# Edge-and-text fusion transformer block: attention plus ternary squared-ReLU FFN

A Trainium2 kernel in raw Bass, and a series of changes to it. Each change is traced through the code, then its result is given.

The kernel takes 32 images, turns each into edge tokens on GpSimd and ScalarE, joins them with 77 text tokens, and runs layer norm, attention with a distance bias, a projection and a ternary feed-forward layer. Each engine walks the same `iterations`: a few unrolled steps, a hardware loop, then more unrolled steps, each cut into 16 slots on TensorE, VectorE and ScalarE, with image `it+1` being prepared while image `it` is in attention and `it-1` and `it-2` are being finished. The sync engine issues all DMAs; TensorE writes PSUM, and VectorE and ScalarE empty it. Eight PSUM tensors are allocated, and the `bank` tensors rotate through the names in `USES`, with `filled` and `drained` counts computed by `bank_uses_before`. All order between engines comes from explicit semaphores, whose thresholds inside the iterations are formulas in `it`.

## The inputs

The reference program's inputs, by name, type and shape:

~~~text
x: float32 [32, 1, 256, 256]
txt: float32 [32, 77, 256]
L0_attn_W_qkv: float32 [768, 256]
L0_attn_b_qkv: float32 [768]
L0_attn_W_out: float32 [256, 256]
L0_attn_b_out: float32 [256]
L0_ffn_fast_b: float32 [16, 16]
L0_ffn_w_fc: float32 [1024, 256]
L0_ffn_w_proj: float32 [256, 1024]
L0_ffn_u: float32 [1024, 16]
L0_ffn_v: float32 [16, 256]
L0_ffn_gate: float32 []
~~~

## The kernel

This version passes the check below.

~~~python
from contextlib import ExitStack
import numpy as np
import concourse.bass as bass
from concourse import mybir
F32 = mybir.dt.float32
BF16 = mybir.dt.bfloat16
F32R = mybir.dt.float32r
I32 = mybir.dt.int32
ALU = mybir.AluOpType
ACT = mybir.ActivationFunctionType
AX = mybir.AxisListType
B, IMG, TXT, D = 32, 256, 77, 256
S = IMG + TXT
P = 128
ROWS = [P, P, S - 2 * P]
NT = len(ROWS)
SP3 = NT * P
H, HD = 16, 16
HID, RANK = 1024, 16
NC = D // P
NM = HID // P
HALF = H // 2
EPS = 1e-5
Q_PARTS = [0, 0, 1, 1, 0, 2]
K_PARTS = [0, 1, 0, 1, 2, 0]
KAUG = HD * len(Q_PARTS)
RING = 8
NQ = 2 * NC
SE = S + 1
BW = S + 2 * P
QK_SLOTS = {6: (0,), 8: (1, 2), 9: (3,)}
FFN_SLOTS = {9: (0, 1), 10: (2, 3), 12: (4, 5), 13: (6, 7)}
SQUARE_SLOTS = {10: 0, 11: 2, 13: 4, 14: 6}
Y_SLOTS = {0: 0, 1: 1, 2: 2}
USES = [
    ("otok2", "prev"), ("y0", "late"), ("y1", "late"), ("y2", "late"),
    ("otok3", "prev"), ("v0", "own"), ("v1", "own"), ("v2", "own"),
    ("xt0", "next"), ("xt1", "next"), ("ont0", "prev"), ("ont1", "prev"),
    ("qk0", "next"), ("proj0", "prev"), ("proj1", "prev"),
    ("otok0", "own"), ("x2t0", "prev"), ("x2t1", "prev"), ("qk1", "next"), ("qk2", "next"),
    ("qk3", "next"), ("ffn0", "prev"), ("ffn1", "prev"), ("ffn2", "prev"), ("ffn3", "prev"),
    ("otok1", "own"), ("ffn4", "prev"), ("ffn5", "prev"), ("ffn6", "prev"), ("ffn7", "prev"),
]
BANKS = 2
BANK_OF = {name: i % BANKS for i, (name, _) in enumerate(USES)}
assert len(USES) % BANKS == 0
SETUP_BANKS = [((n + 1) % BANKS, (n + 1) // BANKS) for n in range(9)]
LOOP_FIRST, LOOP_END = 2, B - 2
def parts_of(it):
    if not isinstance(it, int):
        return ("own", "prev", "late", "next", "load")
    here = (("own", 0 <= it < B), ("prev", 1 <= it <= B), ("late", 2 <= it <= B + 1), ("next", it < B - 1),
            ("load", it < B - 2))
    return tuple(p for p, on in here if on)
def uses_in(k, it, before=None):
    n = 0
    for name, part in USES:
        if name == before:
            break
        n += BANK_OF[name] == k and part in parts_of(it)
    return n
def bank_uses_before(name, it):
    k = BANK_OF[name]
    whole = it if isinstance(it, int) else LOOP_FIRST
    n = (10 + BANKS - 1 - k) // BANKS + sum(uses_in(k, i) for i in range(-1, whole)) + uses_in(k, it, before=name)
    return n if isinstance(it, int) else (it - LOOP_FIRST) * uses_in(k, it) + n
def early_fusion_kernel(nc, x, txt, wqkvT, bqk, q_scale, bv, woT, bo, fast_bT, w_fc, w_proj, uT, v, gate, out):
    ctx = ExitStack()
    with ctx:
        def sb(name, shape, dt=F32):
            return ctx.enter_context(nc.sbuf_tensor(name, shape, dt))
        def psum(name):
            return ctx.enter_context(nc.psum_tensor(name, [P, 512], F32))
        def sem(name):
            return ctx.enter_context(nc.semaphore(name))
        def pair(name, shape):
            return [sb(f"{name}_{part}", shape, F32R) for part in ("high", "low")]
        wqkv = pair("wqkv", [P, NC, 3 * D])
        wo = pair("wo", [P, NC, D])
        w1T = pair("w1T", [P, NC, HID])
        w2T = sb("w2T", [P, NM, D], F32R)
        scale2_bc = sb("scale2_bc", [P, D])
        qscale_sb = sb("qscale_sb", [P, NC])
        bqk_sb = sb("bqk_sb", [P, NQ])
        bias_bc = sb("bias_bc", [P, 2, D])
        ident = sb("ident", [P, P])
        dist = sb("dist", [P, BW])
        mhalf = sb("mhalf", [P, NT])
        imgA = sb("imgA", [P, 2, IMG + 1])
        imgB = sb("imgB", [P, 2, IMG + 1])
        edges = sb("edges", [P, 2, 2, IMG])
        h_new = sb("h_new", [P, NT, D])
        h_bias = sb("h_bias", [P, NT, D])
        h_old = sb("h_old", [P, NT, D])
        stats = sb("stats", [P, 2, NT, 6])
        moments = sb("moments", [P, 2, NT, 2])
        var_eps = sb("var_eps", [P, 2, NT])
        rstd = sb("rstd", [P, 2, NT])
        xn = sb("xn", [P, NT, D])
        xT = pair("xT", [P, NC, SP3])
        qk = sb("qk", [P, NQ, S])
        qk_parts = sb("qk_parts", [P, 3, NQ, S], BF16)
        q_aug = sb("q_aug", [KAUG, H, S], BF16)
        k_aug = sb("k_aug", [KAUG, H, S], BF16)
        v_sb = sb("v_sb", [P, NT, H, 32])
        nscore = sb("nscore", [P, 2, NT, S])
        nmax = sb("nmax", [P, 2, NT])
        probs = sb("probs", [P, 2, NT, S])
        probsT = sb("probsT", [P, RING, NT, S])
        oT = sb("oT", [P, SP3])
        recip = sb("recip", [P, NT, 4])
        o_norm = sb("o_norm", [P, NT, D])
        o_normT = pair("o_normT", [P, NC, SP3])
        h_mid = sb("h_mid", [P, NT, D])
        x2 = sb("x2", [P, NT, D])
        x2T = pair("x2T", [P, NC, SP3])
        relu_T = sb("relu_T", [P, 4, S])
        act_T = pair("act_T", [P, NM, S])
        y_sb = x2
        flat = probsT[:, :, :, :].rearrange("p r t s -> p (r t s)")
        w1_nat = flat[:, 0:NM * D].rearrange("p (m d) -> p m d", m=NM)
        w2_nat = flat[:, NM * D:2 * NM * D].rearrange("p (c m) -> p c m", c=NC)
        t_pos = flat[:, 2 * NM * D:3 * NM * D]
        wqkv_raw = flat[:, 3 * NM * D:3 * NM * D + NC * 3 * D].rearrange("p (c n) -> p c n", c=NC)
        wo_raw = nscore[:, :, :, :].rearrange("p r t s -> p (r t s)")[:, 2 * BW:2 * BW + NC * D] \
            .rearrange("p (c n) -> p c n", c=NC)
        t_neg = qk[:, :, :].rearrange("p j s -> p (j s)")[:, 0:HID]
        scale2_cols = [relu_T[:, c, 0:P] for c in range(NC)]
        dist_i = nscore[:, :, :, :].rearrange("p r t s -> p (r t s)")[:, 0:BW].bitcast(I32)
        dist_f = nscore[:, :, :, :].rearrange("p r t s -> p (r t s)")[:, BW:2 * BW]
        low_uT = probs[0:RANK, :, :, :].rearrange("p r t s -> p (r t s)")[:, 0:HID]
        low_v = xn[0:RANK, 0, :]
        low_bT = xn[0:RANK, 1, 0:RANK]
        low_bv = xn[0:RANK, 2, :]
        gate_bc = recip[:, 0, 0:1]
        bias_row = y_sb[0:1, :, :].rearrange("p t d -> p (t d)")[:, 0:2 * D + 1]
        scale1 = sb("scale1", [P, NM])
        half1 = sb("half1", [P, 2, NM])
        scale2 = sb("scale2", [P, NC])
        half2 = sb("half2", [P, 2, NC])
        score_ps = [psum(f"score_ps{t}") for t in range(NT)]
        turn_ps = [psum("turn_ps0"), psum("turn_ps1")]
        o_ps = psum("o_ps")
        bank = [psum(f"bank{k}") for k in range(BANKS)]
        waits_met = sem("waits_met")
        weights_loaded = sem("weights_loaded")
        pool_step = sem("pool_step")
        consts_ready = sem("consts_ready")
        rows_ready = sem("rows_ready")
        dve_step = sem("dve_step")
        low_filled = sem("low_filled")
        low_ready = sem("low_ready")
        bias_scaled = sem("bias_scaled")
        scale2_ready = sem("scale2_ready")
        filled = [sem(f"bank_filled{k}") for k in range(BANKS)]
        drained = [sem(f"bank_drained{k}") for k in range(BANKS)]
        tokens_loaded = sem("tokens_loaded")
        edges_ready = sem("edges_ready")
        edges_abs = sem("edges_abs")
        edges_sum = sem("edges_sum")
        tokens_ready = sem("tokens_ready")
        stats_done = [sem("stats1_done"), sem("stats2_done")]
        moments_done = [sem("moments1_done"), sem("moments2_done")]
        eps_added = [sem("eps1_added"), sem("eps2_added")]
        rstd_ready = [sem("rstd1_ready"), sem("rstd2_ready")]
        xn_ready = sem("xn_ready")
        x2_ready = sem("x2_ready")
        h_bias_ready = sem("h_bias_ready")
        h_old_loaded = sem("h_old_loaded")
        xT_high = sem("xT_high")
        high_ready = sem("high_ready")
        rest_ready = sem("rest_ready")
        middle_ready = sem("middle_ready")
        low_part_ready = sem("low_part_ready")
        aug_loaded = [sem("aug_loaded0"), sem("aug_loaded1")]
        scores_ready = sem("scores_ready")
        scores_taken = sem("scores_taken")
        probs_ready = sem("probs_ready")
        turned = [sem("turned0"), sem("turned1")]
        turned_taken = [sem("turned_taken0"), sem("turned_taken1")]
        o_ready = sem("o_ready")
        o_taken = sem("o_taken")
        recip_ready = sem("recip_ready")
        o_normT_high = sem("o_normT_high")
        x2T_high = sem("x2T_high")
        squared = sem("squared")
        square_high = sem("square_high")
        y_summed = sem("y_summed")
        squares_ready = sem("squares_ready")
        stored = sem("stored")
        def fill_wait(eng, name, it):
            n = bank_uses_before(name, it)
            if not (isinstance(n, int) and n == 0):
                eng.wait_ge(drained[BANK_OF[name]], n)
        def take_wait(eng, name, it):
            eng.wait_ge(filled[BANK_OF[name]], bank_uses_before(name, it) + 1)
        def wait_alone(eng, semaphore, value):
            eng.wait_ge(semaphore, value)
            if not isinstance(value, int):
                eng.sem_inc(waits_met, 1)
        def step_taken(eng, name, it):
            wait_alone(eng, drained[BANK_OF[name]], bank_uses_before(name, it) + 1)
        def rows(t):
            return ROWS[t]
        def slope(h):
            return float(np.power(np.float32(2.0), np.float32(-8.0 * h / H)))
        def lagged(b, s, lag):
            if s >= lag:
                return b, s - lag
            if isinstance(b, int) and b == 0:
                return None
            return b - 1, s - lag + H
        def turn(b, h, u):
            m = NT * h + u
            return m % 2, b * (NT * H // 2) + m // 2 + 1
        def iterations(eng, body):
            for it in range(-1, LOOP_FIRST):
                body(it)
            with eng.Fori(LOOP_FIRST, LOOP_END) as it:
                body(it)
            for it in range(LOOP_END, B + 2):
                body(it)
        def has(part, it):
            return part in parts_of(it)
        block = ctx.enter_context(nc.Block())
        @block.sync
        def _(sp):
            loads = [
                (wqkv_raw, wqkvT.rearrange("(c p) n -> p c n", p=P)),
                (wo_raw, woT.rearrange("(c p) n -> p c n", p=P)),
                (bqk_sb[:, :], bqk), (qscale_sb[:, :], q_scale),
                (w1_nat, w_fc.rearrange("(m p) d -> p m d", p=P)),
                (w2_nat, w_proj.rearrange("(c p) m -> p c m", p=P)),
                (low_uT, uT), (low_v, v), (low_bT, fast_bT),
                (bias_row[:, 0:D], bv), (bias_row[:, D:2 * D], bo), (bias_row[:, 2 * D:2 * D + 1], gate),
            ]
            sp.sem_inc(stored, 32)
            for dst, src in loads:
                sp.dma_start(dst, src).then_inc(weights_loaded, 16)
            sp.wait_ge(consts_ready, 1)
            def load_tokens(n):
                img = x[n, 0]
                sp.dma_start(imgA[:, :, 0:IMG], img.rearrange("(t p) c -> p t c", p=P)).then_inc(tokens_loaded, 16)
                sp.dma_start(imgB[:, 0, 0:IMG], img[1:P + 1, :]).then_inc(tokens_loaded, 16)
                sp.dma_start(imgB[0:112, 1, 0:IMG], img[P + 1:P + 113, :]).then_inc(tokens_loaded, 16)
                sp.dma_start(imgB[112:127, 1, 0:IMG], img[P + 113:IMG, :]).then_inc(tokens_loaded, 16)
                sp.dma_start(h_new[0:TXT, 2, :], txt[n]).then_inc(tokens_loaded, 16)
            def load_aug(half):
                for aug, parts, block_ in ((q_aug, Q_PARTS, half), (k_aug, K_PARTS, 2 + half)):
                    for i, part in enumerate(parts):
                        sp.dma_start(aug[HD * i:HD * (i + 1), HALF * half:HALF * (half + 1), :],
                                     qk_parts[:, part, block_, :]).then_inc(aug_loaded[half], 16)
            def body(it):
                if isinstance(it, int) and it == -1:
                    load_tokens(0)
                if has("late", it):
                    wait_alone(sp, y_summed, it - 1)
                    sp.dma_start(out[it - 2, 0:2 * P, :].rearrange("(t p) d -> p t d", p=P),
                                 y_sb[:, 0:2, :]).then_inc(stored, 16)
                    sp.dma_start(out[it - 2, 2 * P:S, :], y_sb[0:TXT, 2, :]).then_inc(stored, 16)
                if has("own", it):
                    wait_alone(sp, h_bias_ready, it + 1)
                    if has("prev", it):
                        step_taken(sp, "proj1", it)
                    sp.dma_start(h_old[:, :, :], h_bias[:, :, :]).then_inc(h_old_loaded, 16)
                if has("load", it):
                    wait_alone(sp, xn_ready, it + 2)
                    wait_alone(sp, h_bias_ready, it + 2)
                    load_tokens(it + 2)
                if has("next", it):
                    wait_alone(sp, low_part_ready, it + 2)
                    if has("own", it):
                        wait_alone(sp, scores_ready, it * (NT * H) + NT * HALF)
                    load_aug(0)
                    if has("own", it):
                        wait_alone(sp, scores_ready, it * (NT * H) + NT * H)
                    load_aug(1)
            iterations(sp, body)
            sp.wait_ge(stored, 32 * (B + 1))
        @block.gpsimd
        def _(pool):
            pool.memset(imgA[:, :, :], 0.0)
            pool.memset(imgB[:, :, :], 0.0)
            pool.memset(h_new[:, :, :], 0.0)
            pool.memset(oT[:, :], 1.0)
            pool.memset(v_sb[:, :, :, HD:HD + 1], 1.0)
            pool.memset(v_sb[:, :, :, HD + 1:32], 0.0)
            pool.memset(mhalf[:, :], -0.5).then_inc(consts_ready, 1)
            pool.memset(ident[:, :], 0.0).then_inc(pool_step, 1)
            pool.iota(dist_i, pattern=[[1, BW]], base=-2 * P, channel_multiplier=-1).then_inc(pool_step, 1)
            pool.wait_ge(pool_step, 2)
            pool.affine_select(out=ident[:, :], in_=ident[:, :], compare_op=ALU.not_equal, fill=1.0,
                               base=0, pattern=[[-1, P]], channel_multiplier=1).then_inc(consts_ready, 1)
            pool.wait_ge(weights_loaded, 16 * 12)
            pool.partition_broadcast(bias_bc[:, :, :].rearrange("p a d -> p (a d)"), bias_row[:, 0:2 * D],
                                     channels=P).then_inc(rows_ready, 1)
            pool.partition_broadcast(gate_bc, bias_row[:, 2 * D:2 * D + 1], channels=P).then_inc(rows_ready, 1)
            pool.wait_ge(rows_ready, 2)
            def make_rstd(k, n):
                wait_alone(pool, moments_done[k], n + 1)
                pool.tensor_scalar(var_eps[:, k, :], moments[:, k, :, 1], EPS, None, ALU.add).then_inc(eps_added[k], 1)
                pool.wait_ge(eps_added[k], n + 1)
                pool.tensor_tensor(rstd[:, k, :], var_eps[:, k, :], mhalf[:, :], ALU.pow).then_inc(rstd_ready[k], 1)
            def low_squares(it, chunks):
                for m in chunks:
                    pool.wait_ge(square_high, (it - 1) * 4 + m // 2 + 1)
                    pool.tensor_tensor(act_T[1][:, m:m + 2, :], relu_T[:, m % 4:m % 4 + 2, :],
                                       act_T[0][:, m:m + 2, :].bitcast(F32), ALU.subtract).then_inc(squares_ready, 1)
            def body(it):
                nxt = it + 1
                if has("next", it):
                    pool.wait_ge(tokens_loaded, nxt * 80 + 80)
                    pool.tensor_tensor(edges[:, 0, :, :], imgA[:, :, 0:IMG], imgB[:, :, 1:IMG + 1],
                                       ALU.subtract)
                    pool.tensor_tensor(edges[:, 1, :, :], imgB[:, :, 0:IMG], imgA[:, :, 1:IMG + 1],
                                       ALU.subtract).then_inc(edges_ready, 1)
                    pool.wait_ge(edges_abs, nxt + 1)
                    pool.tensor_tensor(edges[:, 0, :, :], edges[:, 0, :, :], edges[:, 1, :, :],
                                       ALU.add).then_inc(edges_sum, 1)
                    wait_alone(pool, edges_sum, nxt + 1)
                    pool.tensor_scalar(h_new[:, 0:2, :], edges[:, 0, :, :], 0.0, 1.0, ALU.max,
                                       ALU.min).then_inc(tokens_ready, 1)
                if has("late", it):
                    for t in range(NT):
                        step_taken(pool, f"y{t}", it)
                    pool.tensor_tensor(y_sb[:, :, :], y_sb[:, :, :], h_mid[:, :, :], ALU.add).then_inc(y_summed, 1)
                if has("next", it):
                    make_rstd(0, nxt)
                if has("prev", it):
                    make_rstd(1, it - 1)
                if has("next", it):
                    if has("own", it):
                        pool.wait_ge(h_old_loaded, it * 16 + 16)
                    pool.tensor_tensor(h_bias[:, :, :], h_new[:, :, :],
                                       bias_bc[:, 1:2, :].to_broadcast([P, NT, D]),
                                       ALU.add).then_inc(h_bias_ready, 1)
                    pool.wait_ge(high_ready, nxt + 1)
                    pool.tensor_tensor(qk[:, :, :], qk[:, :, :], qk_parts[:, 0, :, :],
                                       ALU.subtract).then_inc(rest_ready, 1)
                if has("prev", it):
                    low_squares(it, (0, 2))
                if has("next", it):
                    pool.wait_ge(middle_ready, nxt + 1)
                    pool.tensor_tensor(qk_parts[:, 2, :, :], qk[:, :, :], qk_parts[:, 1, :, :],
                                       ALU.subtract).then_inc(low_part_ready, 1)
                if has("prev", it):
                    low_squares(it, (4, 6))
            iterations(pool, body)
        @block.scalar
        def _(act):
            act.wait_ge(consts_ready, 2)
            def take(name, it, dst, rows_=P, **how):
                take_wait(act, name, it)
                k = BANK_OF[name]
                act.activation(dst, bank[k][0:rows_, 0:dst.shape[-1]], how.pop("func", ACT.Copy),
                               **how).then_inc(drained[k], 1)
            def take_high(name, it, dst, high):
                take_wait(act, name, it)
                act.activation(dst, bank[BANK_OF[name]][:, 0:SP3], ACT.Copy).then_inc(high, 1)
            def take_turned(b, h, u):
                k, n = turn(b, h, u)
                act.wait_ge(turned[k], n)
                act.activation(probsT[0:rows(u), h % RING, u, :], turn_ps[k][0:rows(u), 0:S],
                               ACT.Copy).then_inc(turned_taken[k], 1)
            def exps(b, h):
                for t in range(NT):
                    act.wait_ge(scores_taken, b * (NT * H) + NT * h + t + 1)
                    if t == 0 and not (isinstance(b, int) and b == 0 and h < 2):
                        two = lagged(b, h, 2)
                        for u in (1, 2):
                            k, n = turn(*two, u)
                            act.wait_ge(turned[k], n)
                    act.activation(probs[0:rows(t), h % 2, t, :], nscore[0:rows(t), h % 2, t, :], ACT.Exp,
                                   bias=nmax[0:rows(t), h % 2, t:t + 1], scale=-1.0).then_inc(probs_ready, 1)
            def body(it):
                nxt, prv = it + 1, it - 1
                for s in range(H):
                    two = lagged(it, s, 2)
                    turning = two and (has("own", it) or (s < 2 and it == B))
                    if turning:
                        b2, h2 = two
                        if not (isinstance(b2, int) and b2 == 0 and h2 < RING):
                            act.wait_ge(o_ready, b2 * 4 + h2 // 4 - 1)
                        take_turned(b2, h2, 0)
                    if s in SQUARE_SLOTS and has("prev", it):
                        m = SQUARE_SLOTS[s]
                        step_taken(act, f"ffn{m}", it)
                        step_taken(act, f"ffn{m + 1}", it)
                        two_chunks = relu_T[:, m % 4:m % 4 + 2, :]
                        act.activation(two_chunks, two_chunks, ACT.Square).then_inc(squared, 1)
                    if (one := lagged(it, s, 1)) and (has("own", it) or (s < 1 and it == B)):
                        exps(*one)
                    if s % 4 == 3 and (got := lagged(it, s, 7)) and (has("own", it) or (s == 3 and it == B)):
                        b, h = got
                        g = h // 4
                        act.wait_ge(o_ready, b * 4 + g + 1)
                        if not (isinstance(b, int) and b == 0 and g == 0):
                            pb, pg = (b, g - 1) if g else (b - 1, 3)
                            take_wait(act, f"otok{pg}", pb + 1 if pg >= 2 else pb)
                        act.activation(oT[:, 0:S], o_ps[:, 0:S], ACT.Copy).then_inc(o_taken, 1)
                    if s == 1 and has("next", it):
                        act.wait_ge(edges_ready, nxt + 1)
                        act.activation(edges[:, :, :, :], edges[:, :, :, :], ACT.Abs).then_inc(edges_abs, 1)
                    if s == 5 and has("next", it):
                        for c in range(NC):
                            take_high(f"xt{c}", it, xT[0][:, c, :], xT_high)
                    if s == 5 and has("prev", it):
                        for c in range(NC):
                            take_high(f"ont{c}", it, o_normT[0][:, c, :], o_normT_high)
                    if s == 8 and has("prev", it):
                        for c in range(NC):
                            take_high(f"x2t{c}", it, x2T[0][:, c, :], x2T_high)
                    if has("next", it):
                        for j in QK_SLOTS.get(s, ()):
                            take(f"qk{j}", it, qk[:, j, :], func=ACT.Identity, bias=bqk_sb[:, j:j + 1],
                                 scale=qscale_sb[:, j:j + 1] if j < NC else 1.0)
                    if s in FFN_SLOTS and has("prev", it):
                        m = FFN_SLOTS[s][0]
                        if not (isinstance(it, int) and it == 1 and m < 4):
                            act.wait_ge(squares_ready, (it - 1) * 4 + m // 2 - 1)
                        take(f"ffn{m}", it, relu_T[:, m % 4, :], func=ACT.Relu)
                    if turning:
                        take_turned(b2, h2, 2)
            act.wait_ge(bias_scaled, 1)
            iterations(act, body)
        @block.vector
        def _(dve):
            steps = [0]
            def step(ins):
                steps[0] += 1
                ins.then_inc(dve_step, 1)
                dve.wait_ge(dve_step, steps[0])
            dve.wait_ge(pool_step, 2)
            step(dve.tensor_copy(dist_f, dist_i))
            step(dve.tensor_scalar(dist[:, :], dist_f, -1.0, None, ALU.mult))
            step(dve.tensor_tensor(dist[:, :], dist_f, dist[:, :], ALU.min))
            def split(parts, src, where):
                step(dve.tensor_copy(parts[0][where], src))
                return dve.tensor_tensor(parts[1][where], src, parts[0][where].bitcast(F32), ALU.subtract)
            dve.wait_ge(weights_loaded, 16 * 12)
            dve.tensor_tensor(bqk_sb[:, 0:NC], bqk_sb[:, 0:NC], qscale_sb[:, :], ALU.mult).then_inc(bias_scaled, 1)
            everything = (slice(None), slice(None), slice(None))
            step(split(wqkv, wqkv_raw, everything))
            step(split(wo, wo_raw, everything))
            for w, n, width, scale, half in ((w1_nat, NM, D, scale1, half1), (w2_nat, NC, HID, scale2, half2)):
                step(dve.tensor_reduce(scale[:, :], w, AX.X, ALU.add, apply_absolute_value=True))
                step(dve.tensor_scalar(scale[:, :], scale[:, :], 1.0 / width, 1e-5, ALU.mult, ALU.max))
                dve.tensor_scalar(half[:, 0, :], scale[:, :], 0.5, None, ALU.mult)
                step(dve.tensor_scalar(half[:, 1, :], scale[:, :], -0.5, None, ALU.mult))
                pos = t_pos.rearrange("p (n w) -> p n w", n=n)
                for i in range(n):
                    neg = t_neg[:, (i % (HID // width)) * width:(i % (HID // width) + 1) * width]
                    dve.tensor_scalar(pos[:, i, :], w[:, i, :], half[:, 0, i:i + 1], None, ALU.is_gt)
                    step(dve.tensor_scalar(neg, w[:, i, :], half[:, 1, i:i + 1], None, ALU.is_lt))
                    step(dve.tensor_tensor(pos[:, i, :] if w is w1_nat else w[:, i, :], pos[:, i, :], neg,
                                           ALU.subtract))
                if w is w1_nat:
                    step(dve.tensor_tensor(pos, pos, w, ALU.subtract))
                    step(dve.tensor_tensor(w, w, pos, ALU.add))
            for c in range(NC):
                last = dve.tensor_copy(scale2_cols[c], scale2[:, c:c + 1].to_broadcast([P, P]))
            last.then_inc(scale2_ready, 1)
            dve.wait_ge(rows_ready, 2)
            dve.wait_ge(filled[0], 1)
            dve.tensor_scalar(low_bv, bank[0][0:RANK, 0:D], gate_bc[0:RANK, :], None,
                              ALU.mult).then_inc(drained[0], 1)
            for m in range(NM):
                k = m % 2
                dve.wait_ge(low_filled, m + 1)
                dve.scalar_tensor_tensor(out=w1_nat[:, m, :], in0=w1_nat[:, m, :], scalar=scale1[:, m:m + 1],
                                         in1=turn_ps[k][:, 0:D], op0=ALU.mult, op1=ALU.add).then_inc(low_ready, 1)
            for n in range(9):
                k, use = SETUP_BANKS[n]
                dve.wait_ge(filled[k], use + 1)
                if n < 4:
                    c, m = n // 2, 4 * (n % 2)
                    last = split(w1T, bank[k][:, :], (slice(None), c, slice(m * P, (m + 4) * P)))
                elif n < 8:
                    m = 2 * (n - 4)
                    last = dve.tensor_copy(w2T[:, m:m + 2, :].rearrange("p m d -> p (m d)"), bank[k][:, :])
                else:
                    last = dve.tensor_copy(scale2_bc[:, :], bank[k][:, 0:D])
                last.then_inc(drained[k], 1)
            def take(name, it, fn):
                take_wait(dve, name, it)
                k = BANK_OF[name]
                fn(bank[k]).then_inc(drained[k], 1)
            def take_low(name, it, parts, c, high, n):
                take_wait(dve, name, it)
                wait_alone(dve, high, n)
                k = BANK_OF[name]
                dve.tensor_tensor(parts[1][:, c, :], bank[k][:, 0:SP3], parts[0][:, c, :].bitcast(F32),
                                  ALU.subtract).then_inc(drained[k], 1)
            def bias_and_max(b, h, tiles):
                for t in tiles:
                    wait_alone(dve, scores_ready, b * (NT * H) + NT * h + t + 1)
                    if t == 0 and not (isinstance(b, int) and b == 0 and h < 2):
                        wait_alone(dve, probs_ready, b * (NT * H) + NT * (h - 1))
                    dve.tensor_tensor_reduce(nscore[0:rows(t), h % 2, t, :],
                                             score_ps[t][0:rows(t), 0:S],
                                             dist[0:rows(t), (2 - t) * P:(2 - t) * P + S],
                                             -slope(h), 3.0e38, ALU.add, ALU.min,
                                             nmax[0:rows(t), h % 2, t:t + 1]).then_inc(scores_taken, 1)
            def layer_norm(k, src, n):
                for t in range(NT):
                    last = dve.bn_stats(stats[:, k, t, :], src[:, t, :])
                last.then_inc(stats_done[k], 1)
                wait_alone(dve, stats_done[k], n + 1)
                for t in range(NT):
                    last = dve.bn_aggr(moments[:, k, t, :], stats[:, k, t, :])
                last.then_inc(moments_done[k], 1)
            def normalize(k, dst, src, n, ready):
                dve.wait_ge(rstd_ready[k], n + 1)
                dve.wait_ge(moments_done[k], n + 1)
                for t in range(NT):
                    last = dve.tensor_scalar(dst[:, t, :], src[:, t, :], moments[:, k, t, 0:1],
                                             rstd[:, k, t:t + 1], ALU.subtract, ALU.mult)
                last.then_inc(ready, 1)
            def head_outputs(b, g, it):
                name = f"otok{g}"
                take_wait(dve, name, it)
                k = BANK_OF[name]
                ps = bank[k][:, 0:SP3].rearrange("p (t j c) -> p t j c", t=NT, j=4)
                dve.reciprocal(recip[:, :, :], ps[:, :, :, HD]).then_inc(recip_ready, 1)
                dve.wait_ge(recip_ready, b * 4 + g + 1)
                dve.tensor_tensor(o_norm[:, :, 64 * g:64 * g + 64].rearrange("p t (j c) -> p t j c", j=4),
                                  ps[:, :, :, 0:HD],
                                  recip[:, :, :].rearrange("p t (j c) -> p t j c", c=1).to_broadcast([P, NT, 4, HD]),
                                  ALU.mult).then_inc(drained[k], 1)
            def body(it):
                nxt, prv = it + 1, it - 1
                for s in range(H):
                    if has("own", it):
                        bias_and_max(it, s, (0, 1))
                    if (two := lagged(it, s, 2)) and (has("own", it) or (s < 2 and it == B)):
                        b, h = two
                        if not (isinstance(b, int) and b == 0 and h < RING):
                            dve.wait_ge(o_ready, b * 4 + h // 4 - 1)
                        k, n = turn(b, h, 1)
                        dve.wait_ge(turned[k], n)
                        dve.tensor_copy(probsT[0:rows(1), h % RING, 1, :],
                                        turn_ps[k][0:rows(1), 0:S]).then_inc(turned_taken[k], 1)
                    if has("own", it):
                        bias_and_max(it, s, (2,))
                    if s == 0 and has("prev", it):
                        head_outputs(prv, 2, it)
                    if s == 3 and has("next", it):
                        dve.wait_ge(tokens_ready, nxt + 1)
                        layer_norm(0, h_new, nxt)
                    if s == 4:
                        if has("prev", it):
                            head_outputs(prv, 3, it)
                        if has("own", it):
                            for t in range(NT):
                                take(f"v{t}", it, lambda ps: dve.tensor_tensor(
                                    v_sb[:, t, :, 0:HD], ps[:, 0:D].rearrange("p (h c) -> p h c", h=H),
                                    bias_bc[:, 0, :].rearrange("p (h c) -> p h c", h=H), ALU.add))
                        if has("next", it):
                            normalize(0, xn, h_new, nxt, xn_ready)
                    if s == 5 and has("next", it):
                        for c in range(NC):
                            take_low(f"xt{c}", it, xT, c, xT_high, nxt * NC + c + 1)
                    if s == 5 and has("prev", it):
                        for c in range(NC):
                            take_low(f"ont{c}", it, o_normT, c, o_normT_high, prv * NC + c + 1)
                    if s == 8 and has("prev", it):
                        if has("own", it):
                            head_outputs(it, 0, it)
                        for c in range(NC):
                            take_low(f"x2t{c}", it, x2T, c, x2T_high, prv * NC + c + 1)
                    if s == 6 and has("prev", it):
                        dve.wait_ge(h_old_loaded, it * 16)
                        if has("late", it):
                            dve.wait_ge(y_summed, it - 1)
                        take("proj0", it, lambda ps: dve.tensor_tensor(
                            h_mid[:, 0:2, :].rearrange("p t d -> p (t d)"), ps[:, :],
                            h_old[:, 0:2, :].rearrange("p t d -> p (t d)"), ALU.add))
                        take("proj1", it, lambda ps: dve.tensor_tensor(h_mid[:, 2, :], ps[:, 0:D],
                                                                       h_old[:, 2, :], ALU.add))
                        step_taken(dve, "proj1", it)
                        layer_norm(1, h_mid, prv)
                    if s == 7 and has("prev", it):
                        dve.wait_ge(stored, it * 32)
                        normalize(1, x2, h_mid, prv, x2_ready)
                    if s == 8 and has("own", it) and not has("prev", it):
                        head_outputs(it, 0, it)
                    if s == 10:
                        if has("next", it):
                            for j in range(NQ):
                                step_taken(dve, f"qk{j}", it)
                            dve.tensor_copy(qk_parts[:, 0, :, :], qk[:, :, :]).then_inc(high_ready, 1)
                    if s == 12 and has("own", it):
                        head_outputs(it, 1, it)
                    if s in FFN_SLOTS and has("prev", it):
                        m = FFN_SLOTS[s][1]
                        if not (isinstance(it, int) and it == 1 and m < 4):
                            dve.wait_ge(squares_ready, (it - 1) * 4 + m // 2 - 1)
                        take(f"ffn{m}", it, lambda ps: dve.tensor_scalar(relu_T[:, m % 4, :], ps[:, 0:S], 0.0, None,
                                                                         ALU.max))
                    if s in SQUARE_SLOTS and has("prev", it):
                        m = SQUARE_SLOTS[s]
                        dve.wait_ge(squared, prv * 4 + m // 2 + 1)
                        dve.tensor_copy(act_T[0][:, m:m + 2, :], relu_T[:, m % 4:m % 4 + 2, :]).then_inc(
                            square_high, 1)
                    if s == 11 and has("next", it):
                        dve.wait_ge(rest_ready, nxt + 1)
                        dve.tensor_copy(qk_parts[:, 1, :, :], qk[:, :, :]).then_inc(middle_ready, 1)
                    if s in Y_SLOTS and has("late", it):
                        t = Y_SLOTS[s]
                        take(f"y{t}", it, lambda ps: dve.tensor_tensor(
                            y_sb[0:rows(t), t, :], ps[0:rows(t), 0:D], scale2_bc[0:rows(t), :], ALU.mult))
            iterations(dve, body)
        @block.tensor
        def _(pe):
            pe.wait_ge(consts_ready, 2)
            pe.wait_ge(weights_loaded, 16 * 12)
            pe.matmul(bank[0][0:RANK, 0:D], low_bT, low_v, start=True, stop=True).then_inc(filled[0], 1)
            pe.wait_ge(drained[0], 1)
            for m in range(NM):
                k = m % 2
                if m >= 2:
                    pe.wait_ge(low_ready, m - 1)
                pe.matmul(turn_ps[k][:, 0:D], low_uT[:, m * P:(m + 1) * P], low_bv, start=True,
                          stop=True).then_inc(low_filled, 1)
            pe.wait_ge(low_ready, NM)
            pe.wait_ge(scale2_ready, 1)
            for n in range(9):
                k, use = SETUP_BANKS[n]
                if use:
                    pe.wait_ge(drained[k], use)
                if n == 8:
                    for c in range(NC):
                        last = pe.matmul(bank[k][:, c * P:(c + 1) * P], scale2_cols[c], ident[:, :],
                                         start=True, stop=True)
                    last.then_inc(filled[k], 1)
                    break
                for i in range(4):
                    if n < 4:
                        src = w1_nat[:, 4 * (n % 2) + i, (n // 2) * P:(n // 2 + 1) * P]
                    else:
                        m, c = 2 * (n - 4) + i // 2, i % 2
                        src = w2_nat[:, c, m * P:(m + 1) * P]
                    last = pe.transpose(bank[k][:, i * P:(i + 1) * P], src, ident[:, :])
                last.then_inc(filled[k], 1)
            def scores(b, h):
                for half in range(2):
                    if h == HALF * half:
                        pe.wait_ge(aug_loaded[half], b * 192 + 192)
                for t in range(NT):
                    n = NT * h + t
                    if not (isinstance(b, int) and b == 0 and h == 0):
                        pe.wait_ge(scores_taken, b * (NT * H) + n - 2)
                    pe.matmul(score_ps[t][0:rows(t), 0:S], q_aug[:, h, t * P:t * P + rows(t)], k_aug[:, h, :],
                              start=True, stop=True).then_inc(scores_ready, 1)
            def transpose_probs(b, h, tiles):
                pe.wait_ge(probs_ready, b * (NT * H) + NT * (h + 1))
                for u in tiles:
                    k, n = turn(b, h, u)
                    if not (isinstance(b, int) and b == 0 and NT * h + u < 2):
                        pe.wait_ge(turned_taken[k], n - 1)
                    for t in range(NT):
                        last = pe.transpose(turn_ps[k][0:rows(u), t * P:t * P + rows(t)],
                                            probs[0:rows(t), h % 2, t, u * P:u * P + rows(u)],
                                            ident[0:rows(t), 0:rows(t)])
                    last.then_inc(turned[k], 1)
            def times_v(b, g):
                for k in range(2):
                    pe.wait_ge(turned_taken[k], b * (NT * H // 2) + 6 * (g + 1))
                if not (isinstance(b, int) and b == 0 and g == 0):
                    pe.wait_ge(o_taken, b * 4 + g)
                if g == 0:
                    for t in range(NT):
                        step_taken(pe, f"v{t}", b)
                for u in range(NT):
                    for j in range(4):
                        h = 4 * g + j
                        last = pe.matmul(o_ps[32 * j:32 * j + 32, 0:S], v_sb[0:rows(u), u, h, :],
                                         probsT[0:rows(u), h % RING, u, :], start=(u == 0), stop=(u == NT - 1))
                last.then_inc(o_ready, 1)
            def fill(name, it, fn):
                fill_wait(pe, name, it)
                k = BANK_OF[name]
                fn(bank[k]).then_inc(filled[k], 1)
            def transpose_rows(src, c):
                def fn(ps):
                    for t in range(NT):
                        last = pe.transpose(ps[:, t * P:(t + 1) * P], src[:, t, c * P:(c + 1) * P], ident[:, :])
                    return last
                return fn
            def split_product(dst, lhs, rhs, n=NC, products=((0, 0), (0, 1), (1, 0))):
                for c in range(n):
                    for a, b in products:
                        last = pe.matmul(dst, lhs(a, c), rhs(b, c), start=(c == 0 and (a, b) == products[0]),
                                         stop=(c == n - 1 and (a, b) == products[-1]))
                return last
            def head_outputs(b, g, it):
                pe.wait_ge(o_taken, b * 4 + g + 1)
                def fn(ps):
                    for t in range(NT):
                        last = pe.transpose(ps[:, t * P:(t + 1) * P], oT[:, t * P:(t + 1) * P], ident[:, :])
                    return last
                fill(f"otok{g}", it, fn)
            def body(it):
                nxt, prv = it + 1, it - 1
                for s in range(H):
                    if has("own", it):
                        scores(it, s)
                    two = lagged(it, s, 2)
                    turning = two and (has("own", it) or (s < 2 and it == B))
                    if turning:
                        transpose_probs(*two, (0, 1))
                    if s % 4 == 3 and (got := lagged(it, s, 7)) and (has("own", it) or (s == 3 and it == B)):
                        times_v(got[0], got[1] // 4)
                    if s == 0 and has("prev", it):
                        head_outputs(prv, 2, it)
                    if s in Y_SLOTS and has("late", it):
                        t = Y_SLOTS[s]
                        pe.wait_ge(squares_ready, (it - 1) * (NM // 2))
                        fill(f"y{t}", it, lambda ps: split_product(
                            ps[0:rows(t), 0:D], lambda a, m: act_T[a][:, m, t * P:t * P + rows(t)],
                            lambda b, m: w2T[:, m, :], n=NM, products=((0, 0), (1, 0))))
                    if s == 4:
                        if has("prev", it):
                            head_outputs(prv, 3, it)
                        if has("own", it):
                            for t in range(NT):
                                fill(f"v{t}", it, lambda ps: split_product(
                                    ps[:, 0:D], lambda a, c: xT[a][:, c, t * P:(t + 1) * P],
                                    lambda b, c: wqkv[b][:, c, 2 * D:3 * D]))
                    if s == 5:
                        if has("next", it):
                            pe.wait_ge(xn_ready, nxt + 1)
                            for c in range(NC):
                                fill(f"xt{c}", it, transpose_rows(xn, c))
                        if has("prev", it):
                            step_taken(pe, "otok3", it)
                            for c in range(NC):
                                fill(f"ont{c}", it, transpose_rows(o_norm, c))
                    if s == 8:
                        if has("own", it):
                            head_outputs(it, 0, it)
                        if has("prev", it):
                            pe.wait_ge(x2_ready, it)
                            for c in range(NC):
                                fill(f"x2t{c}", it, transpose_rows(x2, c))
                    if has("next", it):
                        for j in QK_SLOTS.get(s, ()):
                            if j == 0:
                                for c in range(NC):
                                    step_taken(pe, f"xt{c}", it)
                            fill(f"qk{j}", it, lambda ps: split_product(
                                ps[:, 0:SE], lambda a, c: wqkv[a][:, c, j * P:(j + 1) * P],
                                lambda b, c: xT[b][:, c, 0:SE]))
                    if s == 6 and has("prev", it):
                        for c in range(NC):
                            step_taken(pe, f"ont{c}", it)
                        def proj(ps, tiles):
                            for i, t in enumerate(tiles):
                                last = split_product(ps[:, i * D:(i + 1) * D],
                                                     lambda a, c: o_normT[a][:, c, t * P:(t + 1) * P],
                                                     lambda b, c: wo[b][:, c, :])
                            return last
                        fill("proj0", it, lambda ps: proj(ps, (0, 1)))
                        fill("proj1", it, lambda ps: proj(ps, (2,)))
                    if s == 12 and has("own", it):
                        head_outputs(it, 1, it)
                    if s in FFN_SLOTS and has("prev", it):
                        if s == 9:
                            for c in range(NC):
                                step_taken(pe, f"x2t{c}", it)
                        for m in FFN_SLOTS[s]:
                            fill(f"ffn{m}", it, lambda ps: split_product(
                                ps[:, 0:SE], lambda a, c: w1T[a][:, c, m * P:(m + 1) * P],
                                lambda b, c: x2T[b][:, c, 0:SE]))
                    if turning:
                        transpose_probs(*two, (2,))
            iterations(pe, body)
def kernel(**inputs):
    import concourse.bacc as bacc
    from concourse.bass_utils import run_bass_kernel_spmd
    a = {n: np.asarray(v) for n, v in inputs.items()}
    order = np.arange(2 * D).reshape(NQ, HALF, HD).transpose(0, 2, 1).reshape(-1)
    order = np.concatenate([order, np.arange(2 * D, 3 * D)])
    arrays = {
        "x_dram": a["x"],
        "txt_dram": a["txt"],
        "wqkvT_dram": np.ascontiguousarray(a["L0_attn_W_qkv"][order].T),
        "bqk_dram": np.ascontiguousarray(a["L0_attn_b_qkv"][order[:2 * D]].reshape(NQ, P).T),
        "q_scale_dram": np.array([[HD ** -0.5 / 2.0 ** (-8.0 * (HALF * j + p % HALF) / H) for j in range(NC)]
                                  for p in range(P)], np.float32),
        "bv_dram": np.ascontiguousarray(a["L0_attn_b_qkv"][2 * D:].reshape(1, D)),
        "woT_dram": np.ascontiguousarray(a["L0_attn_W_out"].T),
        "bo_dram": np.ascontiguousarray(a["L0_attn_b_out"].reshape(1, D)),
        "fast_bT_dram": np.ascontiguousarray(a["L0_ffn_fast_b"].T),
        "w_fc_dram": a["L0_ffn_w_fc"],
        "w_proj_dram": a["L0_ffn_w_proj"],
        "uT_dram": np.ascontiguousarray(a["L0_ffn_u"].T),
        "v_dram": a["L0_ffn_v"],
        "gate_dram": np.ascontiguousarray(a["L0_ffn_gate"].reshape(1, 1)),
    }
    nc = bacc.Bacc("TRN2", target_bir_lowering=False, num_devices=1)
    args = [nc.dram_tensor(n, v.shape, mybir.dt.from_np(v.dtype), kind="ExternalInput").ap()
            for n, v in arrays.items()]
    out = nc.dram_tensor("out_dram", (B, S, D), F32, kind="ExternalOutput").ap()
    early_fusion_kernel(nc, *args, out)
    return run_bass_kernel_spmd(nc, [arrays], core_ids=[0]).results[0]["out_dram"]
~~~

## The check

Each version is built for the chip and then run in the instruction-level simulator with its race detector on. The run must end, and the outputs must be finite and agree with the reference within bounds. A version can fail by a data race (a PSUM bank conflict among them), a semaphore race, a deadlock, NaN or inf, wrong values, a read of memory that it has not written, or a refusal by the build. The simulator fills memory that was never written with NaN and refuses most reads of bytes that still belong to an earlier tile.

## Change 1, to the kernel above

~~~diff
--- before.py
+++ after.py
@@ -28,20 +28,21 @@
 NQ = 2 * NC
 SE = S + 1
 BW = S + 2 * P
-QK_SLOTS = {6: (0,), 8: (1, 2), 9: (3,)}
-FFN_SLOTS = {9: (0, 1), 10: (2, 3), 12: (4, 5), 13: (6, 7)}
-SQUARE_SLOTS = {10: 0, 11: 2, 13: 4, 14: 6}
+QK_SLOTS = {6: (0,), 8: (1,), 9: (2, 3)}
+FFN_SLOTS = {10: (0, 1), 12: (2, 3), 13: (4, 5), 14: (6, 7)}
+SQUARE_SLOTS = {11: 0, 13: 2, 14: 4, 15: 6}
 Y_SLOTS = {0: 0, 1: 1, 2: 2}
 USES = [
-    ("otok2", "prev"), ("y0", "late"), ("y1", "late"), ("y2", "late"),
-    ("otok3", "prev"), ("v0", "own"), ("v1", "own"), ("v2", "own"),
+    ("otok2", "prev"), ("y0", "late"), ("y1", "late"), ("y2", "late"), ("pv3", "prev"),
+    ("otok3", "prev"), ("v01", "own"), ("v2", "own"),
     ("xt0", "next"), ("xt1", "next"), ("ont0", "prev"), ("ont1", "prev"),
-    ("qk0", "next"), ("proj0", "prev"), ("proj1", "prev"),
+    ("qk0", "next"), ("proj0", "prev"), ("proj1", "prev"), ("pv0", "own"),
     ("otok0", "own"), ("x2t0", "prev"), ("x2t1", "prev"), ("qk1", "next"), ("qk2", "next"),
-    ("qk3", "next"), ("ffn0", "prev"), ("ffn1", "prev"), ("ffn2", "prev"), ("ffn3", "prev"),
-    ("otok1", "own"), ("ffn4", "prev"), ("ffn5", "prev"), ("ffn6", "prev"), ("ffn7", "prev"),
+    ("qk3", "next"), ("ffn0", "prev"), ("ffn1", "prev"), ("pv1", "own"), ("otok1", "own"),
+    ("ffn2", "prev"), ("ffn3", "prev"), ("ffn4", "prev"), ("ffn5", "prev"), ("ffn6", "prev"), ("ffn7", "prev"),
+    ("pv2", "own"),
 ]
-BANKS = 2
+BANKS = 3
 BANK_OF = {name: i % BANKS for i, (name, _) in enumerate(USES)}
 assert len(USES) % BANKS == 0
 SETUP_BANKS = [((n + 1) % BANKS, (n + 1) // BANKS) for n in range(9)]
~~~

The change rewrites `USES` with `pv0` to `pv3` and `v01`, raises `BANKS` from two to three, and moves several query/key, FFN and square slots. Two things are to be checked: whether every name that `fill`, `take` and `step_taken` look up has an entry in `USES`, and whether `score_ps`, `turn_ps`, `o_ps` and the `bank` tensors together fit in PSUM.

`fill`, `take` and `step_taken` all hand a name to `bank_uses_before`, which starts with `k = BANK_OF[name]`. The vector and tensor bodies still ask for `f"v{t}"` for three tiles. The new `USES` holds `("v01", "own")` and `("v2", "own")`, so `v0` and `v1` have no key, while `pv0` to `pv3` are looked up by no body. The list has 33 entries, so `assert len(USES) % BANKS == 0` holds. The missing keys are a fault, but the lookups sit in engine bodies defined after `block = ctx.enter_context(nc.Block())`.

The PSUM tensors are allocated before that. `psum` asks for `[P, 512]` in F32, which is 2,048 bytes per partition. `score_ps` takes three, `turn_ps` two, `o_ps` one and `bank` now three: nine tensors, 18 KiB, all held open by `ctx`. The PSUM page of the Trainium skill gives a partition eight banks of 2 KiB, 16 KiB. `bank0` and `bank1` take the seventh and eighth, and nothing is left for `bank2`. The build stops there, before any body asks for `v0`.

Verdict: the build refuses it.

Result: the version was refused by the build.

~~~text
AssertionError: ran out of PSUM while allocating tensor bank2 (dt.float32[128, 512])
  line 806, in kernel: early_fusion_kernel(nc, *args, out)
  line 145, in early_fusion_kernel: bank = [psum(f"bank{k}") for k in range(BANKS)]
  line 74, in psum: return ctx.enter_context(nc.psum_tensor(name, [P, 512], F32))
~~~

## Change 2, to the kernel above

~~~diff
--- before.py
+++ after.py
@@ -251,8 +251,11 @@
                         sp.dma_start(aug[HD * i:HD * (i + 1), HALF * half:HALF * (half + 1), :],
                                      qk_parts[:, part, block_, :]).then_inc(aug_loaded[half], 16)
             def body(it):
-                if isinstance(it, int) and it == -1:
-                    load_tokens(0)
+                if has("next", it):
+                    if not (isinstance(it, int) and it == -1):
+                        wait_alone(sp, xn_ready, it + 1)
+                        wait_alone(sp, h_bias_ready, it + 1)
+                    load_tokens(it + 1)
                 if has("late", it):
                     wait_alone(sp, y_summed, it - 1)
                     sp.dma_start(out[it - 2, 0:2 * P, :].rearrange("(t p) d -> p t d", p=P),
~~~

The change makes the sync engine call `load_tokens(it + 1)` at the head of every iteration with a next image, and leaves the `"load"` block below as it is. Two things are to be checked: whether each transfer into `imgA`, `imgB` and `h_new` starts only after their last readers, and whether `tokens_loaded` reaches `nxt * 80 + 80` only through image `nxt`'s loads.

At `it` = -1 the head calls `load_tokens(0)`; the `"load"` block then waits for `xn_ready` and `h_bias_ready` at 1 and calls `load_tokens(1)`. At `it` = 0 the head waits for the same two counts at 1, already met, and calls `load_tokens(1)` again. Between the two, the sync engine waits only for `low_part_ready` at 1, which GpSimd raises in iteration -1. In iteration 0 GpSimd waits for `tokens_loaded` at 160, which image 0 and the first load of image 1 supply, and reads `imgA` and `imgB` in its two subtractions. No wait places the repeated transfer after those reads, so it can write `imgA` while GpSimd reads it: a data race.

Those repeated bytes equal the ones already there, but the count is a second, real fault. Images 1 to 31 are each loaded twice at 80 apiece. In iteration 1 GpSimd waits for 240 as proof of image 2, and the repeat of image 1 reaches 240. The overlap in iteration 0 comes earlier and is met first.

Verdict: it fails with a data race.

Result: the version failed with a data race.

~~~text
RaceCondition: Single-core race (core 0)
WRITE(imgA) without proper synchronization with prior op READ(imgA) which is Pool instruction #29, but this WRITE is only synchronized with Pool instructions through #28. The current op is SDMA packets on HWDGE queue of SP (qSPDynamicHW) engines 0,1,2,3,4,5,6,7,8,9,10,11,12,13,14,15 (#46 on engine 0).
Prior Instruction I-409 :  PL TensorTensor wait:S[tokens_loaded]>=160 out=[dt.float32@edges_set:[[1024, 128], [1, 512]]] in=[dt.float32@imgA_set:[[514, 128], [257, 2], [1, 256]], dt.float32@imgB_set+1:[[514, 128], [257, 2], [1, 256]]] op=AluOpType.subtract 
[cut]
~~~

## Change 3, to the kernel above

~~~diff
--- before.py
+++ after.py
@@ -30,7 +30,7 @@
 BW = S + 2 * P
 QK_SLOTS = {6: (0,), 8: (1, 2), 9: (3,)}
 FFN_SLOTS = {9: (0, 1), 10: (2, 3), 12: (4, 5), 13: (6, 7)}
-SQUARE_SLOTS = {10: 0, 11: 2, 13: 4, 14: 6}
+SQUARE_SLOTS = {10: (0,), 11: (2,), 13: (4,), 14: (6,)}
 Y_SLOTS = {0: 0, 1: 1, 2: 2}
 USES = [
     ("otok2", "prev"), ("y0", "late"), ("y1", "late"), ("y2", "late"),
@@ -45,12 +45,11 @@
 BANK_OF = {name: i % BANKS for i, (name, _) in enumerate(USES)}
 assert len(USES) % BANKS == 0
 SETUP_BANKS = [((n + 1) % BANKS, (n + 1) // BANKS) for n in range(9)]
-LOOP_FIRST, LOOP_END = 2, B - 2
+LOOP_FIRST, LOOP_END = 2, B - 1
 def parts_of(it):
     if not isinstance(it, int):
-        return ("own", "prev", "late", "next", "load")
-    here = (("own", 0 <= it < B), ("prev", 1 <= it <= B), ("late", 2 <= it <= B + 1), ("next", it < B - 1),
-            ("load", it < B - 2))
+        return ("own", "prev", "late", "next")
+    here = (("own", 0 <= it < B), ("prev", 1 <= it <= B), ("late", 2 <= it <= B + 1), ("next", it < B - 1))
     return tuple(p for p, on in here if on)
 def uses_in(k, it, before=None):
     n = 0
@@ -251,8 +250,11 @@
                         sp.dma_start(aug[HD * i:HD * (i + 1), HALF * half:HALF * (half + 1), :],
                                      qk_parts[:, part, block_, :]).then_inc(aug_loaded[half], 16)
             def body(it):
-                if isinstance(it, int) and it == -1:
-                    load_tokens(0)
+                if has("next", it):
+                    if not (isinstance(it, int) and it == -1):
+                        wait_alone(sp, xn_ready, it + 1)
+                        wait_alone(sp, h_bias_ready, it + 1)
+                    load_tokens(it + 1)
                 if has("late", it):
                     wait_alone(sp, y_summed, it - 1)
                     sp.dma_start(out[it - 2, 0:2 * P, :].rearrange("(t p) d -> p t d", p=P),
@@ -301,11 +303,15 @@
                 pool.tensor_scalar(var_eps[:, k, :], moments[:, k, :, 1], EPS, None, ALU.add).then_inc(eps_added[k], 1)
                 pool.wait_ge(eps_added[k], n + 1)
                 pool.tensor_tensor(rstd[:, k, :], var_eps[:, k, :], mhalf[:, :], ALU.pow).then_inc(rstd_ready[k], 1)
-            def low_squares(it, chunks):
+            def squares(it, chunks):
                 for m in chunks:
+                    step_taken(pool, f"ffn{m}", it)
+                    step_taken(pool, f"ffn{m + 1}", it)
+                    two = relu_T[:, m % 4:m % 4 + 2, :]
+                    pool.tensor_tensor(two, two, two, ALU.mult).then_inc(squared, 1)
                     pool.wait_ge(square_high, (it - 1) * 4 + m // 2 + 1)
-                    pool.tensor_tensor(act_T[1][:, m:m + 2, :], relu_T[:, m % 4:m % 4 + 2, :],
-                                       act_T[0][:, m:m + 2, :].bitcast(F32), ALU.subtract).then_inc(squares_ready, 1)
+                    pool.tensor_tensor(act_T[1][:, m:m + 2, :], two, act_T[0][:, m:m + 2, :].bitcast(F32),
+                                       ALU.subtract).then_inc(squares_ready, 1)
             def body(it):
                 nxt = it + 1
                 if has("next", it):
@@ -329,22 +335,23 @@
                 if has("prev", it):
                     make_rstd(1, it - 1)
                 if has("next", it):
+                    pool.wait_ge(high_ready, nxt + 1)
+                    pool.tensor_tensor(qk[:, :, :], qk[:, :, :], qk_parts[:, 0, :, :],
+                                       ALU.subtract).then_inc(rest_ready, 1)
+                if has("prev", it):
+                    squares(it, (0, 2))
+                if has("next", it):
+                    pool.wait_ge(middle_ready, nxt + 1)
+                    pool.tensor_tensor(qk_parts[:, 2, :, :], qk[:, :, :], qk_parts[:, 1, :, :],
+                                       ALU.subtract).then_inc(low_part_ready, 1)
+                if has("prev", it):
+                    squares(it, (4, 6))
+                if has("next", it):
                     if has("own", it):
                         pool.wait_ge(h_old_loaded, it * 16 + 16)
                     pool.tensor_tensor(h_bias[:, :, :], h_new[:, :, :],
                                        bias_bc[:, 1:2, :].to_broadcast([P, NT, D]),
                                        ALU.add).then_inc(h_bias_ready, 1)
-                    pool.wait_ge(high_ready, nxt + 1)
-                    pool.tensor_tensor(qk[:, :, :], qk[:, :, :], qk_parts[:, 0, :, :],
-                                       ALU.subtract).then_inc(rest_ready, 1)
-                if has("prev", it):
-                    low_squares(it, (0, 2))
-                if has("next", it):
-                    pool.wait_ge(middle_ready, nxt + 1)
-                    pool.tensor_tensor(qk_parts[:, 2, :, :], qk[:, :, :], qk_parts[:, 1, :, :],
-                                       ALU.subtract).then_inc(low_part_ready, 1)
-                if has("prev", it):
-                    low_squares(it, (4, 6))
             iterations(pool, body)
         @block.scalar
         def _(act):
@@ -382,12 +389,6 @@
                         if not (isinstance(b2, int) and b2 == 0 and h2 < RING):
                             act.wait_ge(o_ready, b2 * 4 + h2 // 4 - 1)
                         take_turned(b2, h2, 0)
-                    if s in SQUARE_SLOTS and has("prev", it):
-                        m = SQUARE_SLOTS[s]
-                        step_taken(act, f"ffn{m}", it)
-                        step_taken(act, f"ffn{m + 1}", it)
-                        two_chunks = relu_T[:, m % 4:m % 4 + 2, :]
-                        act.activation(two_chunks, two_chunks, ACT.Square).then_inc(squared, 1)
                     if (one := lagged(it, s, 1)) and (has("own", it) or (s < 1 and it == B)):
                         exps(*one)
                     if s % 4 == 3 and (got := lagged(it, s, 7)) and (has("own", it) or (s == 3 and it == B)):
@@ -598,10 +599,10 @@
                         take(f"ffn{m}", it, lambda ps: dve.tensor_scalar(relu_T[:, m % 4, :], ps[:, 0:S], 0.0, None,
                                                                          ALU.max))
                     if s in SQUARE_SLOTS and has("prev", it):
-                        m = SQUARE_SLOTS[s]
-                        dve.wait_ge(squared, prv * 4 + m // 2 + 1)
-                        dve.tensor_copy(act_T[0][:, m:m + 2, :], relu_T[:, m % 4:m % 4 + 2, :]).then_inc(
-                            square_high, 1)
+                        for m in SQUARE_SLOTS[s]:
+                            dve.wait_ge(squared, prv * 4 + m // 2 + 1)
+                            dve.tensor_copy(act_T[0][:, m:m + 2, :], relu_T[:, m % 4:m % 4 + 2, :]).then_inc(
+                                square_high, 1)
                     if s == 11 and has("next", it):
                         dve.wait_ge(rest_ready, nxt + 1)
                         dve.tensor_copy(qk_parts[:, 1, :, :], qk[:, :, :]).then_inc(middle_ready, 1)
~~~

The change loads tokens at the head of each iteration with a next image, drops the `"load"` part, extends the loop, moves the squaring to `squares` on GpSimd, and computes `h_bias` last there. Two things are to be checked: whether the waits on `h_bias_ready`, `h_old_loaded` and `tokens_loaded` form no cycle, and whether `squared`, `square_high` and `squares_ready` order every access to `relu_T`.

The head loads image 0 at -1 and image `it+1` for `it` = 0 to 30; `parts_of` no longer returns `"load"`, so `load_tokens(it + 2)` is never issued. Five DMAs of 16 make 80 per image, matching `nxt * 80 + 80`. The head's counts `it + 1` come from iteration `it-1`: VectorE's normalization in slot 4 and GpSimd's closing `h_bias` addition. The copy into `h_old` then needs `proj1` drained in slot 6, whose own wait, `it * 16`, is the previous copy. Only GpSimd's last instruction needs `it * 16 + 16`. Each of these waits points backwards, so they close no cycle.

ScalarE writes even chunks of `relu_T`, VectorE odd ones, each raising `drained`. `squares` waits for both, multiplies in place and raises `squared`; VectorE copies and raises `square_high`; GpSimd then subtracts and raises `squares_ready`. A later ReLU waits for `(it - 1) * 4 + m // 2 - 1`: chunk 4 at `it` = 2 needs 5, which is four from iteration 1 plus one for chunks 0 and 1. VectorE copies chunk 2 before raising `middle_ready`, matching GpSimd's order.

Verdict: it passes the check.

Result: the version passed the check.

## Change 4, on top of change 3

~~~diff
--- before.py
+++ after.py
@@ -265,10 +265,6 @@
                     if has("prev", it):
                         step_taken(sp, "proj1", it)
                     sp.dma_start(h_old[:, :, :], h_bias[:, :, :]).then_inc(h_old_loaded, 16)
-                if has("load", it):
-                    wait_alone(sp, xn_ready, it + 2)
-                    wait_alone(sp, h_bias_ready, it + 2)
-                    load_tokens(it + 2)
                 if has("next", it):
                     wait_alone(sp, low_part_ready, it + 2)
                     if has("own", it):
@@ -571,8 +567,6 @@
                             take_low(f"x2t{c}", it, x2T, c, x2T_high, prv * NC + c + 1)
                     if s == 6 and has("prev", it):
                         dve.wait_ge(h_old_loaded, it * 16)
-                        if has("late", it):
-                            dve.wait_ge(y_summed, it - 1)
                         take("proj0", it, lambda ps: dve.tensor_tensor(
                             h_mid[:, 0:2, :].rearrange("p t d -> p (t d)"), ps[:, :],
                             h_old[:, 0:2, :].rearrange("p t d -> p (t d)"), ALU.add))
~~~

The change deletes the sync engine's `"load"` block and the vector engine's wait on `y_summed` ahead of `proj0`. Two things are to be checked: whether GpSimd's addition of `h_mid` into `y_sb` is ordered before the `proj0` write of `h_mid` in every iteration with a `"late"` part, and whether `load_tokens(it + 1)` alone brings in every image once.

In iteration `it` GpSimd's `y_sb` addition reads `h_mid` of image `it-2`, and VectorE's `proj0` in slot 6 overwrites it with image `it-1`. While `"next"` holds, slot 4's `normalize(0, xn, h_new, nxt, xn_ready)` waits for `rstd_ready[0]`, which GpSimd raises after the addition. By the GPSIMD page of the Trainium skill each core finishes its share of one instruction before the next, and completion needs all eight cores, so the read is over.

`"next"` ends at `it` = 30. At 31 `"prev"` and `"late"` hold without it, and that wait vanishes. `h_old_loaded` at 496 is met by the copy of iteration 30, issued after `y_summed` reached 29, not 30. TensorE's `squares_ready` at 120 covers GpSimd only through iteration 30. `make_rstd(1, it - 1)` follows `proj0`. After draining `y2`, VectorE can therefore write `h_mid` while GpSimd reads it: a data race.

The loads are sound. `parts_of` never returned `"load"` in the version it starts from, and the head brings in images 0 to 31 once each.

Verdict: it fails with a data race.

Result: the version failed with a data race.

~~~text
RaceCondition: Single-core race (core 0)
WRITE(h_mid) without proper synchronization with prior op READ(h_mid) which is Pool instruction #637, but this WRITE is only synchronized with Pool instructions through #635.
Prior Instruction I-491 :  PL TensorTensor wait:S[bank_drained1]>=463 out=[dt.float32@x2_set:[[768, 128], [1, 768]]] in=[dt.float32@x2_set:[[768, 128], [1, 768]], dt.float32@h_mid_set:[[768, 128], [1, 768]]] op=AluOpType.add  update:S[y_summed]++1
Current Instruction I-3026 : DVE TensorTensor wait:S[bank_filled1]>=467 out=[dt.float32@h_mid_set:[[768, 128], [1, 512]]] in=[dt.float32@bank1_set:[[512, 128], [1, 512]], dt.float32@h_old_set:[[768, 128], [1, 512]]] op=AluOpType.add  update:S[bank_drained1]++1
~~~

## Change 5, on top of change 3

~~~diff
--- before.py
+++ after.py
@@ -45,11 +45,12 @@
 BANK_OF = {name: i % BANKS for i, (name, _) in enumerate(USES)}
 assert len(USES) % BANKS == 0
 SETUP_BANKS = [((n + 1) % BANKS, (n + 1) // BANKS) for n in range(9)]
-LOOP_FIRST, LOOP_END = 2, B - 1
+LOOP_FIRST, LOOP_END = 2, B - 2
 def parts_of(it):
     if not isinstance(it, int):
-        return ("own", "prev", "late", "next")
-    here = (("own", 0 <= it < B), ("prev", 1 <= it <= B), ("late", 2 <= it <= B + 1), ("next", it < B - 1))
+        return ("own", "prev", "late", "next", "load")
+    here = (("own", 0 <= it < B), ("prev", 1 <= it <= B), ("late", 2 <= it <= B + 1), ("next", it < B - 1),
+            ("load", it < B - 2))
     return tuple(p for p, on in here if on)
 def uses_in(k, it, before=None):
     n = 0
@@ -265,10 +266,6 @@
                     if has("prev", it):
                         step_taken(sp, "proj1", it)
                     sp.dma_start(h_old[:, :, :], h_bias[:, :, :]).then_inc(h_old_loaded, 16)
-                if has("load", it):
-                    wait_alone(sp, xn_ready, it + 2)
-                    wait_alone(sp, h_bias_ready, it + 2)
-                    load_tokens(it + 2)
                 if has("next", it):
                     wait_alone(sp, low_part_ready, it + 2)
                     if has("own", it):
~~~

The change sets `LOOP_END` back to `B - 2`, returns `"load"` to `parts_of`, and deletes the sync engine's block that tests for it. Two things are to be checked: whether `load_tokens(it + 1)` alone brings in each image exactly once, and whether `bank_uses_before` gives matching counts on both sides of the new boundary between the loop and the unrolled iterations.

After this diff no line tests for `"load"`, so returning it from `parts_of` issues nothing. The head loads image 0 at `it` = -1, images 1 and 2 in iterations 0 and 1, images 3 to 30 in loop iterations 2 to 29, and image 31 in unrolled iteration 30; 31 has no `"next"`. That is 32 loads of 80, and GpSimd's final wait, `nxt * 80 + 80` with `nxt` = 31, is 2,560. Each load from image 1 on waits for `xn_ready` and `h_bias_ready` at `it + 1`, after the last reads of `h_new` and the two subtractions on `imgA` and `imgB`. Each image arrives once, over finished readers.

Before iteration 2, `bank_uses_before` counts 28 uses on bank 0 and 26 on bank 1, and each full iteration adds 15 to both. The loop form at 30 is 28 × 15 = 420 more: 448 and 446. Iteration 30, now an integer, sums -1 to 29 and gives the same. It still has `"own"`, `"prev"`, `"late"` and `"next"`, and no `USES` entry carries `"load"`. All engines share `iterations`, so fills and drains agree across the boundary.

Verdict: it passes the check.

Result: the version passed the check.
